# A change to a kernel

A Trainium2 kernel in Tile for eight cores. Each change is traced through the code before it is run; then its result is given, and at the end why.

## The inputs

From the reference program:

~~~python
kernel_name = 'mk_decoder_postln_d1_seqx_r8_54f964'
~~~

The reference program's inputs, by name, type and shape, before any split over the cores:

~~~text
x: bfloat16 [8, 128, 512]
ctx_4096: bfloat16 [8, 128, 512]
L0_attn_w_qkv: bfloat16 [512, 6144]
L0_attn_w_o: bfloat16 [4096, 512]
L0_xattn_Wq: bfloat16 [512, 4096]
L0_xattn_Wk: bfloat16 [512, 1024]
L0_xattn_Wv: bfloat16 [512, 1024]
L0_xattn_Wo: bfloat16 [4096, 512]
L0_xattn_q_norm_w: bfloat16 [128]
L0_xattn_k_norm_w: bfloat16 [128]
L0_ffn_w1q: bfloat16 [1376, 128]
L0_ffn_a1: bfloat16 [2, 512]
L0_ffn_b1: bfloat16 [1376, 2]
L0_ffn_w3q: bfloat16 [1376, 128]
L0_ffn_a3: bfloat16 [2, 512]
L0_ffn_b3: bfloat16 [1376, 2]
L0_ffn_w2q: bfloat16 [512, 344]
L0_ffn_a2: bfloat16 [2, 1376]
L0_ffn_b2: bfloat16 [512, 2]
~~~

## The kernel

This version passes the check below. Lines that stand in the diff are not repeated here, as marked.

~~~python
import numpy as np
import concourse.bass as bass
from concourse import mybir
from concourse.replica_groups import get_hbm_peer
A = mybir.ActivationFunctionType
ALU = mybir.AluOpType
AX = mybir.AxisListType
BF = mybir.dt.bfloat16
F32 = mybir.dt.float32
ALL = [list(range(8))]
NH, NKV, D, S, H = 32, 8, 128, 128, 512
# ... lines 12 to 18 stand in the diff
    return {
        "x": m,
        "ctx_4096": m,
        "L0_attn_w_o": ("hbm", None),
        "L0_xattn_Wq": (None, "hbm"),
        "L0_xattn_Wk": (None, "hbm"),
        "L0_xattn_Wv": (None, "hbm"),
        "L0_xattn_Wo": ("hbm", None),
    }
def kernel(tc, ins, outs):
    nc = tc.nc
    V, SC, G, PE, SP = nc.vector, nc.scalar, nc.gpsimd, nc.tensor, nc.sync
    pos = np.arange(S)
    rel = pos[:, None] - pos[None, :]
    dist = np.where(rel >= 0, np.sqrt(np.maximum(rel, 0)), 1e30).astype(np.float32)
    dist2 = np.stack([dist, dist / 16.0]).astype(np.float32)
    slopes = [float(2.0 ** (-(h + 1) / 4.0)) for h in range(16)]
    dist_d = nc.inline_tensor(dist2, name="dist_tab")
    ident_d = nc.inline_tensor(np.eye(128, dtype=np.float32), name="ident_tab")
    with (
        tc.sbuf_pool(name="const", bufs=1) as cp,
        tc.sbuf_pool(name="w", bufs=1) as wp,
        tc.sbuf_pool(name="act", bufs=1) as ap,
        tc.sbuf_pool(name="rot", bufs=2) as rp,
        tc.sbuf_pool(name="small", bufs=4) as sp,
        tc.psum_pool(name="pj", bufs=2) as pj,
        tc.psum_pool(name="psc", bufs=3) as psc,
        tc.psum_pool(name="ppt", bufs=1) as ppt,
        tc.psum_pool(name="ppv", bufs=1) as ppv,
        tc.psum_pool(name="pacc", bufs=1) as pacc,
    ):
        rcv = [ap.tile([128, 512], BF, name=f"rcv{i}") for i in range(2)]
        rch = [ap.tile([HT, 512], BF, name=f"rch{i}") for i in range(2)]
        rco = [ap.tile([HT, 512], F32, name=f"rco{i}") for i in range(2)]
        every = [ap.tile([HT, 8, 512], BF, name=f"every{i}") for i in range(2)]
        shared = [t[:] for t in rcv + rch + rco + every]
        with tc.collective(replica_groups=ALL, shared_outs=shared, sems=6) as cc:
            body(tc, ins, outs, cc, rcv, rch, rco, every, cp, wp, ap, rp, sp, pj, psc, ppt, ppv, pacc,
                 dist_d, ident_d, slopes)
def body(tc, ins, outs, cc, rcv, rch, rco, every, cp, wp, ap, rp, sp, pj, psc, ppt, ppv, pacc,
# ... lines 59 to 65 stand in the diff
    ident_f = cp.tile([128, 128], F32, name="ident_f")
    SC.dma_start(out=ident_f[:], in_=ident_d[:])
    SC.dma_start(out=xb[0][:], in_=ins["x"][0])
    dist_s = cp.tile([128, 128], F32, name="dist_s")
    wqkv = ins["L0_attn_w_qkv"].rearrange("(k p) c -> p k c", p=128)
    wod = ins["L0_attn_w_o"].rearrange("(h p) c -> p h c", p=128)
    swkv = [wp.tile([128, 4, 2, 256], BF, name=f"swkv{i}") for i in range(2)]
    swq, swo, xwq, xwo = [None] * 4, [None] * 4, [None] * 4, [None] * 4
    def wtile():
        return wp.tile([128, 4, 512], BF, name="wt", bufs=12)
    def load_skv(i, j):
        SP.dma_start(out=swkv[i][:, :, j, :], in_=wqkv[:, :, bass.ds(par * 512 + (4096 + 1024 * j + 256 * i), 256)])
    def load_sq(g):
        swq[g] = wtile()
        SP.dma_start(out=swq[g][:], in_=wqkv[:, :, bass.ds(par * 2048 + 512 * g, 512)])
    def load_so(g):
        swo[g] = wtile()
        SP.dma_start(out=swo[g][:], in_=wod[:, 4 * g : 4 * g + 4, :])
    load_skv(0, 0)
    load_sq(0)
    load_skv(0, 1)
    SP.dma_start(out=dist_s[:], in_=dist_d.rearrange("t p f -> p t f")[:, bass.ds(par, 1), :])
# ... lines 88 to 97 stand in the diff
    for b in range(2):
        SP.dma_start(out=cb[b][:], in_=ins["ctx_4096"][b])
    wk = wp.tile([128, 4, 512], BF, name="wk")
    SP.dma_start(out=wk[:], in_=ins["L0_xattn_Wk"].rearrange("(k p) c -> p k c", p=128))
    wv = wp.tile([128, 4, 512], BF, name="wv")
    SP.dma_start(out=wv[:], in_=ins["L0_xattn_Wv"].rearrange("(k p) c -> p k c", p=128))
    nw = sp.tile([128, 2], BF, name="nw", bufs=1)
    SP.dma_start(out=nw[:, 0:1], in_=ins["L0_xattn_q_norm_w"].rearrange("(p o) -> p o", o=1))
    SP.dma_start(out=nw[:, 1:2], in_=ins["L0_xattn_k_norm_w"].rearrange("(p o) -> p o", o=1))
    wqd = ins["L0_xattn_Wq"].rearrange("(k p) c -> p k c", p=128)
    wo2d = ins["L0_xattn_Wo"].rearrange("(h p) c -> p h c", p=128)
    for g in range(4):
        xwq[g] = wtile()
        SP.dma_start(out=xwq[g][:], in_=wqd[:, :, 512 * g : 512 * g + 512])
        xwo[g] = wtile()
        SP.dma_start(out=xwo[g][:], in_=wo2d[:, 4 * g : 4 * g + 4, :])
    fw, fbT = {}, {}
    fbx = wp.tile([4, 2, 1376], BF, name="fbx")
    G.memset(fbx[:], 0.0)
    for i, n in enumerate(("1", "3")):
        t = wp.tile([128, 4, 3, 128], BF, name=f"fw{n}")
        src = ins[f"L0_ffn_w{n}q"].rearrange("(c h) k -> h c k", c=4)
        for j in range(3):
            SP.dma_start(out=t[0 : FR[j], :, j, :], in_=src[j * 128 : j * 128 + FR[j]])
        fw[n] = t
        with nc.allow_non_contiguous_dma(reason="transposed low-rank factor"):
            SP.dma_start(out=fbx[2 * i : 2 * i + 2, i, :], in_=ins[f"L0_ffn_b{n}"].rearrange("h r -> r h"))
        fbT[n] = i
    fw2 = wp.tile([128, 4, CH], BF, name="fw2")
    SP.dma_start(out=fw2[:], in_=ins["L0_ffn_w2q"].rearrange("(c p) k -> p c k", p=128))
    b2T = wp.tile([2, 512], BF, name="b2T")
    a13 = wp.tile([4, 512], BF, name="a13")
    a2 = wp.tile([2, 1376], BF, name="a2")
    with nc.allow_non_contiguous_dma(reason="transposed low-rank factor"):
        SP.dma_start(out=b2T[:], in_=ins["L0_ffn_b2"].rearrange("d r -> r d"))
    SP.dma_start(out=a13[0:2, :], in_=ins["L0_ffn_a1"][:, :])
    SP.dma_start(out=a13[2:4, :], in_=ins["L0_ffn_a3"][:, :])
    SP.dma_start(out=a2[:], in_=ins["L0_ffn_a2"][:, :])
    ident = cp.tile([128, 128], BF, name="ident")
# ... lines 137 to 150 stand in the diff
            G.tensor_scalar(out=bias[g][:, h * 128 : h * 128 + 128], in0=dist_s[:],
                            scalar1=-slopes[4 * g + h], scalar2=1.0, op0=ALU.mult, op1=ALU.mult)
    def transpose4(src, dst, n=128):
        ps = ppt.tile([128, 4, n], BF, name="pt")
        for k in range(4):
            PE.transpose(ps[:, k, :], src[:, k * 128 : k * 128 + 128], ident[0:n, 0:n])
        V.tensor_copy(out=dst[:], in_=ps[:].rearrange("p a b -> p (a b)"))
    def peers(sem, inc, acquire, sends):
        for arm in tc.SwitchCoreId([mybir.EngineType.Pool], n=128):
            p = get_hbm_peer(arm.pa)
            sends(arm.logical % 2, p.peer_pid, p.peer_routing_id, p.peer_dma_mask, arm.pa)
        cc.wait_inc(sem, inc, acquire=acquire)
    def allreduce_send(i, src, dst):
        def f(h, pid, rid, mask, pa):
            cc.remote_dma(dst[:], src[:], remote_sem=cc.sems[i], pid=pid, routing_id=rid, dma_engine_mask=mask)
        peers(cc.sems[i], 16, [dst[:]], f)
    def scatter_send(i, src, own, dst, dsto):
        def f(h, pid, rid, mask, pa):
            o = (1 - h) * HT
            cc.remote_dma(dst[:], src[o : o + HT, :], remote_sem=cc.sems[i], pid=pid, routing_id=rid, dma_engine_mask=mask)
            o = h * HT
            cc.remote_dma(dsto[:], own[o : o + HT, :], remote_sem=cc.sems[i], pid=pa.pnc, routing_id=pa.rid,
                          dma_engine_mask=mask)
        peers(cc.sems[i], 32, [dst[:], dsto[:]], f)
    xT = [ap.tile([128, 512], BF, name=f"xT{b}") for b in range(2)]
# ... lines 176 to 185 stand in the diff
            for k in range(4):
                PE.matmul(ps[:, j * 128 : j * 128 + 128], w[:, k, 0, j * 128 : j * 128 + 128],
                          xT[b][:, k * 128 : k * 128 + 128], start=k == 0, stop=k == 3)
        for k in range(4):
# ... lines 190 to 270 stand in the diff
            PE.matmul(ps[:], src[:, k * 128 : k * 128 + 128], wk[:, k, :], start=k == 0, stop=k == 3)
        kn = rp.tile([128, 4, 128], BF, name="kn")
# ... lines 273 to 532 stand in the diff
~~~

## The check

Each version is built for the chip and then run in the instruction-level simulator with its race detector on. The run must end, and the outputs must be finite and agree with the reference within bounds. A version can fail by a data race, a semaphore race, a deadlock, NaN or inf, wrong values, a read of memory that it has not written, or a refusal by the build. The simulator fills memory that was never written with NaN and refuses most reads of bytes that still belong to an earlier tile. Tile gives a tile its slot at its first write; tiles of one tag take their slots in the order in which the code first writes them, while other ready work may be reordered; a deadlock over slots is found when the kernel is built. The race detector takes semaphore waits and drains, with what follows from them, as order. Queue order serves between TensorE's matmuls and transposes, except in the row-tile case below; on another engine it does not order a compute instruction's write after an earlier compute instruction's read, whatever the distance. It also counts as data races, when nothing orders them, two engines on one PSUM bank and 32-partition quadrant, reads included; two matmuls from different row tiles of one tiling mode into one bank and quadrant; and two Pool instructions in which different Q7 cores both read or both write the same 16 partitions, the cores being counted from each operand's start partition. A wait on an engine's compute instruction covers its earlier compute instructions. Most reads of SBUF or PSUM bytes last written under another tensor's name are refused, padding included.

## Change 1, to the kernel above

~~~diff
--- before.py
+++ after.py
@@ -12,7 +12,7 @@
 FR = (128, 128, 88)
 CH = 344
 HT = 64
-SELF = [(0, 0), (1, 0), (0, 1), (1, 1), (0, 2), (0, 3), (1, 2), (1, 3)]
+SELF = [(0, 0), (0, 1), (1, 0), (0, 2), (0, 3), (1, 1), (1, 2), (1, 3)]
 CROSS = [(0, 0), (0, 1), (0, 2), (0, 3), (1, 0), (1, 1), (1, 2), (1, 3)]
 def input_shard_spec():
     m = (("core_a", "core_b"), None, None)
@@ -59,7 +59,7 @@
          dist_d, ident_d, slopes):
     nc = tc.nc
     V, SC, G, PE, SP = nc.vector, nc.scalar, nc.gpsimd, nc.tensor, nc.sync
-    SC.preload_act_table_set("natural_log_exp_and_others")
+    SC.preload_act_table_set("exp_and_others")
     par = SP.partition_id() % 2
     xb = [ap.tile([128, 512], BF, name=f"xb{b}") for b in range(2)]
     cb = [ap.tile([128, 512], BF, name=f"cb{b}") for b in range(2)]
@@ -88,10 +88,10 @@
     SP.dma_start(out=xb[1][:], in_=ins["x"][1])
     load_sq(1)
     load_so(0)
+    load_so(1)
     load_skv(1, 0)
+    load_sq(2)
     load_skv(1, 1)
-    load_sq(2)
-    load_so(1)
     load_sq(3)
     load_so(2)
     load_so(3)
@@ -137,14 +137,6 @@
     V.tensor_copy(out=ident[:], in_=ident_f[:])
     ones = cp.tile([128, 1], BF, name="ones")
     V.memset(ones[:], 1.0)
-    epsln = cp.tile([128, 1], F32, name="epsln")
-    V.memset(epsln[:], 1e-5)
-    epsrms = cp.tile([128, 1], F32, name="epsrms")
-    V.memset(epsrms[:], 1e-6)
-    lnsc = cp.tile([128, 1], F32, name="lnsc")
-    V.memset(lnsc[:], float(-0.5 * np.log(128.0)))
-    one_f = cp.tile([128, 1], F32, name="one_f")
-    V.memset(one_f[:], 1.0)
     bias = [ap.tile([128, 512], F32, name=f"bias{g}") for g in range(4)]
     for g in range(4):
         for h in range(4):
@@ -176,10 +168,15 @@
     cT = [ap.tile([128, 512], BF, name=f"cT{b}") for b in range(2)]
     x1 = [ap.tile([128, 512], BF, name=f"x1{b}") for b in range(2)]
     x1T = [ap.tile([128, 512], BF, name=f"x1T{b}") for b in range(2)]
+    x2 = [ap.tile([HT, 512], BF, name=f"x2{b}") for b in range(2)]
     U = [dict() for _ in range(16)]
+    UNITS = SELF + CROSS
     kvs = {}
     acc = {}
-    def s_kv(b, i):
+    SCL = float(D ** -0.5)
+    def rsqrt(out, in_, eps):
+        G.tensor_scalar(out=out, in0=in_, scalar1=eps, scalar2=-0.5, op0=ALU.add, op1=ALU.pow)
+    def kv(b, i):
         ps = pj.tile([128, 512], F32, name="pj")
         w = swkv[i]
         for j in range(2):
@@ -190,81 +187,172 @@
             PE.matmul(ps[:, 256:512], xT[b][:, k * 128 : k * 128 + 128], w[:, k, 1, :], start=k == 0, stop=k == 3)
         kvs[b, i] = rp.tile([128, 512], BF, name="skv", bufs=4)
         V.tensor_copy(out=kvs[b, i][:], in_=ps[:])
-    def qproj(u, w, src, scale):
+    def Q(t):
+        b, g = UNITS[t]
+        w, src = (swq[g], xT[b]) if t < 8 else (xwq[g], x1T[b])
         ps = pj.tile([128, 512], F32, name="pj")
         for h in range(4):
             for k in range(4):
                 PE.matmul(ps[:, h * 128 : h * 128 + 128], w[:, k, h * 128 : h * 128 + 128],
                           src[:, k * 128 : k * 128 + 128], start=k == 0, stop=k == 3)
+        U[t]["qps"] = ps
+    def qe(t):
+        u = U[t]
         u["qT"] = rp.tile([128, 512], BF, name="qT", bufs=3)
-        SC.activation(out=u["qT"][:], in_=ps[:], func=A.Copy, scale=scale)
-    def s_scores(t):
-        u, (b, g) = U[t], SELF[t]
-        kT = kvs[b, g // 2][:, (g % 2) * 128 : (g % 2) * 128 + 128]
-        ps = psc.tile([128, 512], F32, name="sc")
+        SC.activation(out=u["qT"][:], in_=u["qps"][:], func=A.Copy, scale=SCL if t < 8 else 1.0)
+        if t >= 8:
+            u["sq"] = rp.tile([128, 512], BF, name="qsq")
+            V.tensor_tensor(out=u["sq"][:], in0=u["qT"][:], in1=u["qT"][:], op=ALU.mult)
+    def ss(t):
+        u = U[t]
+        pss = pj.tile([128, 4], F32, name="pj")
         for h in range(4):
-            PE.matmul(ps[:, h * 128 : h * 128 + 128], u["qT"][:, h * 128 : h * 128 + 128], kT, start=True, stop=True)
-        sb = rp.tile([128, 4, 128], F32, name="sb")
-        V.tensor_tensor(out=sb[:].rearrange("p a b -> p (a b)"), in0=ps[:], in1=bias[g][:], op=ALU.add)
-        nm = sp.tile([128, 4], F32, name="nm")
-        V.tensor_reduce(out=nm[:], in_=sb[:], axis=AX.X, op=ALU.max, negate=True)
-        P = rp.tile([128, 4, 128], BF, name="P")
-        sm = sp.tile([128, 4], F32, name="sm")
-        for h in range(4):
-            SC.activation(out=P[:, h, :], in_=sb[:, h, :], func=A.Exp,
-                          bias=nm[:, h : h + 1], accum_out=sm[:, h : h + 1])
-        r = sp.tile([128, 4], F32, name="r")
-        V.reciprocal(out=r[:], in_=sm[:])
-        u["Pn"] = rp.tile([128, 4, 128], BF, name="Pn")
-        G.tensor_tensor(out=u["Pn"][:], in0=P[:], in1=r[:].unsqueeze(2).broadcast_to([128, 4, 128]), op=ALU.mult)
-    def s_T(t):
+            PE.matmul(pss[:, h : h + 1], u["sq"][:, h * 128 : h * 128 + 128], ones[:], start=True, stop=True)
+        sss = sp.tile([128, 4], F32, name="sss")
+        V.tensor_copy(out=sss[:], in_=pss[:])
+        u["rq"] = sp.tile([128, 4], F32, name="rq")
+        rsqrt(u["rq"][:], sss[:], 128e-6)
+    def Sc(t):
+        u, (b, g) = U[t], UNITS[t]
+        u["sm"] = sp.tile([128, 4], F32, name="sm")
+        u["r"] = sp.tile([128, 4], F32, name="r")
+        u["nm"] = sp.tile([128, 4], F32, name="nm")
+        if t < 8:
+            kT = kvs[b, g // 2][:, (g % 2) * 128 : (g % 2) * 128 + 128]
+            ps = psc.tile([128, 512], F32, name="sc")
+            for h in range(4):
+                PE.matmul(ps[:, h * 128 : h * 128 + 128], u["qT"][:, h * 128 : h * 128 + 128], kT, start=True, stop=True)
+            u["sb"] = rp.tile([128, 4, 128], F32, name="sb")
+            V.tensor_tensor(out=u["sb"][:].rearrange("p a b -> p (a b)"), in0=ps[:], in1=bias[g][:], op=ALU.add)
+            V.tensor_reduce(out=u["nm"][:], in_=u["sb"][:], axis=AX.X, op=ALU.max, negate=True)
+            u["P"] = rp.tile([128, 4, 128], BF, name="P")
+            return
+        u["bs"] = sp.tile([128, 4], F32, name="bs")
+        u["sc"] = []
+        for i in range(2):
+            ps = psc.tile([128, 2, 256], F32, name="sc")
+            for j in range(2):
+                h = 2 * i + j
+                PE.matmul(ps[:, j, :], u["qT"][:, h * 128 : h * 128 + 128], kTx[b][:, g, :], start=True, stop=True)
+            u["sc"].append(ps)
+        for i in range(2):
+            a, e = 2 * i, 2 * i + 2
+            V.tensor_reduce(out=u["nm"][:, a:e], in_=u["sc"][i][:], axis=AX.X, op=ALU.max, negate=True)
+            V.tensor_tensor(out=u["bs"][:, a:e], in0=u["nm"][:, a:e], in1=u["rq"][:, a:e], op=ALU.mult)
+        u["P"] = rp.tile([128, 4, 256], BF, name="P")
+    def ex(t, i):
         u = U[t]
-        pt = ppt.tile([128, 512], BF, name="pt")
-        for h in range(4):
-            PE.transpose(pt[:, h * 128 : h * 128 + 128], u["Pn"][:, h, :], ident[:])
-        u["PT"] = rp.tile([128, 512], BF, name="PT")
-        V.tensor_copy(out=u["PT"][:], in_=pt[:])
-    def s_PV(t):
-        u, (b, g) = U[t], SELF[t]
-        vv = kvs[b, g // 2][:, 256 + (g % 2) * 128 : 384 + (g % 2) * 128]
+        for j in range(2):
+            h = 2 * i + j
+            if t < 8:
+                SC.activation(out=u["P"][:, h, :], in_=u["sb"][:, h, :], func=A.Exp,
+                              bias=u["nm"][:, h : h + 1], accum_out=u["sm"][:, h : h + 1])
+            else:
+                SC.activation(out=u["P"][:, h, :], in_=u["sc"][i][:, j, :], func=A.Exp, bias=u["bs"][:, h : h + 1],
+                              scale=u["rq"][:, h : h + 1], accum_out=u["sm"][:, h : h + 1])
+    def rc(t, i):
+        u = U[t]
+        n = 128 if t < 8 else 256
+        a, e = (2 * i, 2 * i + 2) if t >= 8 else (0, 4)
+        if t < 8 and i == 0:
+            return
+        if "Pn" not in u:
+            u["Pn"] = rp.tile([128, 4, n], BF, name="Pn")
+        V.reciprocal(out=u["r"][:, a:e], in_=u["sm"][:, a:e])
+        G.tensor_tensor(out=u["Pn"][:, a:e, :], in0=u["P"][:, a:e, :],
+                        in1=u["r"][:, a:e].unsqueeze(2).broadcast_to([128, e - a, n]), op=ALU.mult)
+    def T(t):
+        u = U[t]
+        if t < 8:
+            pt = ppt.tile([128, 512], BF, name="pt")
+            for h in range(4):
+                PE.transpose(pt[:, h * 128 : h * 128 + 128], u["Pn"][:, h, :], ident[:])
+            u["PT"] = rp.tile([128, 512], BF, name="PT")
+        else:
+            pt = ppt.tile([128, 2, 2, 2, 128], BF, name="pt")
+            u["PT"] = rp.tile([128, 2, 2, 256], BF, name="PT")
+            for i in range(2):
+                for kb in range(2):
+                    for j in range(2):
+                        PE.transpose(pt[:, i, kb, j, :], u["Pn"][:, 2 * i + j, kb * 128 : kb * 128 + 128], ident[:])
+        u["pt"] = pt
+    def te(t, i):
+        u = U[t]
+        if t < 8:
+            if i == 0:
+                V.tensor_copy(out=u["PT"][:], in_=u["pt"][:])
+        else:
+            V.tensor_copy(out=u["PT"][:, i].rearrange("p a b -> p (a b)"),
+                          in_=u["pt"][:, i].rearrange("p a b c -> p (a b c)"))
+    def PV(t):
+        u, (b, g) = U[t], UNITS[t]
         pv = ppv.tile([128, 512], F32, name="pv")
-        PE.matmul(pv[:], vv, u["PT"][:], start=True, stop=True)
+        if t < 8:
+            vv = kvs[b, g // 2][:, 256 + (g % 2) * 128 : 384 + (g % 2) * 128]
+            PE.matmul(pv[:], vv, u["PT"][:], start=True, stop=True)
+        else:
+            for i in range(2):
+                for kb in range(2):
+                    PE.matmul(pv[:, i * 256 : i * 256 + 256], vx[b][:, kb, g * 128 : g * 128 + 128],
+                              u["PT"][:, i, kb, :], start=kb == 0, stop=kb == 1)
         u["oT"] = rp.tile([128, 512], BF, name="oT")
         SC.activation(out=u["oT"][:], in_=pv[:], func=A.Copy)
-    def oproj(a, u, w, first, last):
+    def O(t):
+        b, g = UNITS[t]
+        w = swo[g] if t < 8 else xwo[g]
+        if g == 0:
+            acc[b] = psc.tile([128, 512], F32, name="sc") if t < 8 and b == 1 else pacc.tile([128, 512], F32, name="acc")
         for h in range(4):
-            PE.matmul(a[:], u["oT"][:, h * 128 : h * 128 + 128], w[:, h, :],
-                      start=first and h == 0, stop=last and h == 3)
-    def s_O(t):
-        b, g = SELF[t]
-        if g == 0:
-            acc[b] = pacc.tile([128, 512], F32, name="acc") if b == 0 else psc.tile([128, 512], F32, name="sc")
-        oproj(acc[b], U[t], swo[g], g == 0, g == 3)
-    def norm(t, out, n):
+            PE.matmul(acc[b][:], U[t]["oT"][:, h * 128 : h * 128 + 128], w[:, h, :],
+                      start=g == 0 and h == 0, stop=g == 3 and h == 3)
+    L = [dict() for _ in range(6)]
+    def nstat(k, n):
+        l = L[k]
         st = sp.tile([128, 6], F32, name="st")
-        V.bn_stats(out=st[0:n], in_=t[0:n])
-        mv = sp.tile([128, 2], F32, name="mv")
-        V.bn_aggr(out=mv[0:n], in_=st[0:n])
-        l = sp.tile([128, 1], F32, name="lnl")
-        SC.activation(out=l[0:n], in_=mv[0:n, 1:2], func=A.Ln, bias=epsln[0:n])
-        rs = sp.tile([128, 1], F32, name="lnr")
-        SC.activation(out=rs[0:n], in_=l[0:n], func=A.Exp, scale=-0.5)
-        V.tensor_scalar(out=out[:], in0=t[0:n], scalar1=mv[0:n, 0:1], scalar2=rs[0:n],
+        V.bn_stats(out=st[0:n], in_=l["z"][0:n])
+        l["mv"] = sp.tile([128, 2], F32, name="mv")
+        V.bn_aggr(out=l["mv"][0:n], in_=st[0:n])
+        l["rs"] = sp.tile([128, 1], F32, name="lnr")
+        rsqrt(l["rs"][0:n], l["mv"][0:n, 1:2], 1e-5)
+    def nout(k, n, out):
+        l = L[k]
+        V.tensor_scalar(out=out[:], in0=l["z"][0:n], scalar1=l["mv"][0:n, 0:1], scalar2=l["rs"][0:n],
                         op0=ALU.subtract, op1=ALU.mult)
-    def ln1(b):
-        snd = ap.tile([128, 512], BF, name="snd", bufs=2)
-        SC.activation(out=snd[:], in_=acc[b][:], func=A.Copy)
-        t = ap.tile([128, 512], F32, name="lnt", bufs=2)
-        V.tensor_tensor(out=t[:], in0=acc[b][:], in1=xb[b][:], op=ALU.add)
-        allreduce_send(b, snd, rcv[b])
-        V.tensor_tensor(out=t[:], in0=t[:], in1=rcv[b][:], op=ALU.add)
-        norm(t, x1[b], 128)
+    def red_out(k):
+        l, b = L[k], k % 2
+        l["snd"] = ap.tile([128, 512], BF, name="snd", bufs=2)
+        SC.activation(out=l["snd"][:], in_=acc[b][:], func=A.Copy)
+        l["t"] = ap.tile([128, 512], F32, name="lnt", bufs=2)
+        V.tensor_tensor(out=l["t"][:], in0=acc[b][:], in1=(xb if k < 2 else x1)[b][:], op=ALU.add)
+    def red_send(k):
+        l, b = L[k], k % 2
+        if k < 2:
+            allreduce_send(k, l["snd"], rcv[b])
+        else:
+            scatter_send(k, l["snd"], l["t"], rch[b], rco[b])
+    def red_in(k):
+        l, b = L[k], k % 2
+        if k < 2:
+            l["z"] = l["t"]
+            V.tensor_tensor(out=l["z"][:], in0=l["t"][:], in1=rcv[b][:], op=ALU.add)
+            nstat(k, 128)
+        else:
+            l["z"] = ap.tile([HT, 512], F32, name="lnz", bufs=2)
+            V.tensor_tensor(out=l["z"][:], in0=rco[b][:], in1=rch[b][:], op=ALU.add)
+            nstat(k, HT)
+    def red_norm(k):
+        if k < 2:
+            nout(k, 128, x1[k])
+        else:
+            nout(k, HT, x2[k - 2])
     wqk = sp.tile([128, 1], F32, name="wqk", bufs=1)
-    V.tensor_tensor(out=wqk[:], in0=nw[:, 0:1], in1=nw[:, 1:2], op=ALU.mult)
     kTx = [ap.tile([128, 4, 256], BF, name=f"kTx{b}") for b in range(2)]
     vx = [ap.tile([128, 2, 512], BF, name=f"vx{b}") for b in range(2)]
-    kns = {}
-    def x_k(b, t):
+    K = {}
+    def norm_weights():
+        V.tensor_tensor(out=wqk[:], in0=nw[:, 0:1], in1=nw[:, 1:2], op=ALU.mult)
+        V.tensor_scalar(out=wqk[:], in0=wqk[:], scalar1=float(np.sqrt(128.0)), scalar2=None, op0=ALU.mult)
+    def xk(b, t):
         src = (cT, x1T)[t][b]
         ps = pj.tile([128, 512], F32, name="pj")
         for k in range(4):
@@ -273,260 +361,255 @@
         SC.activation(out=kn[:].rearrange("p a b -> p (a b)"), in_=ps[:], func=A.Copy)
         sq = rp.tile([128, 4, 128], BF, name="ksq", bufs=1)
         V.tensor_tensor(out=sq[:], in0=kn[:], in1=kn[:], op=ALU.mult)
-        ss = sp.tile([128, 4], F32, name="kss")
-        V.tensor_reduce(out=ss[:], in_=sq[:], axis=AX.X, op=ALU.add)
-        l = sp.tile([128, 4], F32, name="kl")
-        SC.activation(out=l[:], in_=ss[:], func=A.Ln, scale=1.0 / 128, bias=epsrms[:])
+        s = sp.tile([128, 4], F32, name="kss")
+        V.tensor_reduce(out=s[:], in_=sq[:], axis=AX.X, op=ALU.add)
+        K[b, t] = (kn, s)
+    def xkk(b, t):
+        kn, s = K[b, t]
         rk = sp.tile([128, 4], F32, name="rk")
-        SC.activation(out=rk[:], in_=l[:], func=A.Exp, scale=-0.5)
+        rsqrt(rk[:], s[:], 128e-6)
         kk = rp.tile([128, 4, 128], BF, name="kk")
         G.tensor_tensor(out=kk[:], in0=kn[:], in1=rk[:].unsqueeze(2).broadcast_to([128, 4, 128]), op=ALU.mult)
-        kns[b, t] = kk
-    def x_kT(b, t):
+        K[b, t] = kk
+    def xkT(b, t):
         pt = ppt.tile([128, 512], BF, name="pt")
         for h in range(4):
-            PE.transpose(pt[:, h * 128 : h * 128 + 128], kns[b, t][:, h, :], ident[:])
+            PE.transpose(pt[:, h * 128 : h * 128 + 128], K[b, t][:, h, :], ident[:])
         V.tensor_scalar(out=kTx[b][:, :, t * 128 : t * 128 + 128],
                         in0=pt[:].rearrange("p (a b) -> p a b", b=128),
                         scalar1=wqk[:], scalar2=None, op0=ALU.mult)
-    def x_v(b, t):
+    def xv(b, t):
         src = (cT, x1T)[t][b]
         ps = pj.tile([128, 512], F32, name="pj")
         for k in range(4):
             PE.matmul(ps[:], src[:, k * 128 : k * 128 + 128], wv[:, k, :], start=k == 0, stop=k == 3)
         SC.activation(out=vx[b][:, t, :], in_=ps[:], func=A.Copy)
-    def x_q(t):
-        b, g = CROSS[t - 8]
-        u = U[t]
-        qproj(u, xwq[g], x1T[b], 1.0)
-        u["sq"] = rp.tile([128, 512], BF, name="qsq")
-        V.tensor_tensor(out=u["sq"][:], in0=u["qT"][:], in1=u["qT"][:], op=ALU.mult)
-    def x_ss(t):
-        u = U[t]
-        pss = pj.tile([128, 4], F32, name="pj")
-        for h in range(4):
-            PE.matmul(pss[:, h : h + 1], u["sq"][:, h * 128 : h * 128 + 128], ones[:], start=True, stop=True)
-        l = sp.tile([128, 4], F32, name="ql")
-        SC.activation(out=l[:], in_=pss[:], func=A.Ln, scale=1.0 / 128, bias=epsrms[:])
-        u["rq"] = sp.tile([128, 4], F32, name="rq")
-        SC.activation(out=u["rq"][:], in_=l[:], func=A.Exp, scale=-0.5, bias=lnsc[:])
-    def x_scores(t):
-        b, g = CROSS[t - 8]
-        u = U[t]
-        sc = []
-        for i in range(2):
-            ps = psc.tile([128, 2, 256], F32, name="sc")
-            for j in range(2):
-                h = 2 * i + j
-                PE.matmul(ps[:, j, :], u["qT"][:, h * 128 : h * 128 + 128], kTx[b][:, g, :], start=True, stop=True)
-            sc.append(ps)
-        P = rp.tile([128, 4, 256], BF, name="P")
-        u["Pn"] = rp.tile([128, 4, 256], BF, name="Pn")
-        sm = sp.tile([128, 4], F32, name="sm")
-        nm = sp.tile([128, 4], F32, name="nm")
-        bs = sp.tile([128, 4], F32, name="bs")
-        r = sp.tile([128, 4], F32, name="r")
-        rq = u["rq"]
-        for i in range(2):
-            a, e = 2 * i, 2 * i + 2
-            ps = sc[i]
-            V.tensor_reduce(out=nm[:, a:e], in_=ps[:], axis=AX.X, op=ALU.max, negate=True)
-            V.tensor_tensor(out=bs[:, a:e], in0=nm[:, a:e], in1=rq[:, a:e], op=ALU.mult)
-            for j in range(2):
-                h = a + j
-                SC.activation(out=P[:, h, :], in_=ps[:, j, :], func=A.Exp, bias=bs[:, h : h + 1],
-                              scale=rq[:, h : h + 1], accum_out=sm[:, h : h + 1])
-            V.reciprocal(out=r[:, a:e], in_=sm[:, a:e])
-            G.tensor_tensor(out=u["Pn"][:, a:e, :], in0=P[:, a:e, :],
-                            in1=r[:, a:e].unsqueeze(2).broadcast_to([128, 2, 256]), op=ALU.mult)
-    def x_T(t):
-        u = U[t]
-        pt = ppt.tile([128, 2, 2, 2, 128], BF, name="pt")
-        u["PT"] = rp.tile([128, 2, 2, 256], BF, name="PT")
-        for i in range(2):
-            for kb in range(2):
-                for j in range(2):
-                    PE.transpose(pt[:, i, kb, j, :], u["Pn"][:, 2 * i + j, kb * 128 : kb * 128 + 128], ident[:])
-        for i in range(2):
-            V.tensor_copy(out=u["PT"][:, i].rearrange("p a b -> p (a b)"),
-                          in_=pt[:, i].rearrange("p a b c -> p (a b c)"))
-    def x_PV(t):
-        b, g = CROSS[t - 8]
-        u = U[t]
-        pv = ppv.tile([128, 512], F32, name="pv")
-        u["oT"] = rp.tile([128, 512], BF, name="oT")
-        for i in range(2):
-            for kb in range(2):
-                PE.matmul(pv[:, i * 256 : i * 256 + 256], vx[b][:, kb, g * 128 : g * 128 + 128], u["PT"][:, i, kb, :],
-                          start=kb == 0, stop=kb == 1)
-        V.tensor_copy(out=u["oT"][:], in_=pv[:])
-    def x_O(t):
-        b, g = CROSS[t - 8]
-        if g == 0:
-            acc[b] = pacc.tile([128, 512], F32, name="acc")
-        oproj(acc[b], U[t], xwo[g], g == 0, g == 3)
-    x2 = [ap.tile([HT, 512], BF, name=f"x2{b}") for b in range(2)]
-    def ln2(b):
-        snd = ap.tile([128, 512], BF, name="snd", bufs=2)
-        SC.activation(out=snd[:], in_=acc[b][:], func=A.Copy)
-        t = ap.tile([128, 512], F32, name="lnt", bufs=2)
-        V.tensor_tensor(out=t[:], in0=acc[b][:], in1=x1[b][:], op=ALU.add)
-        scatter_send(2 + b, snd, t, rch[b], rco[b])
-        z = ap.tile([HT, 512], F32, name="lnz", bufs=1)
-        V.tensor_tensor(out=z[:], in0=rco[b][:], in1=rch[b][:], op=ALU.add)
-        norm(z, x2[b], HT)
     fwT = {n: ap.tile([128, 4, 3, 128], BF, name=f"fwT{n}") for n in ("1", "3")}
     w2T = ap.tile([128, 3, 512], BF, name="w2T")
     a13T = ap.tile([128, 4, 4], BF, name="a13T")
     a2T = ap.tile([128, 4, 3, 2], BF, name="a2T")
-    def prep_w(n, c):
-        pt = psc.tile([128, 3, 128], BF, name="sc")
+    def prep_w(n, c, pool, tag):
+        pt = pool.tile([128, 3, 128], BF, name=tag)
         for j in range(3):
             PE.transpose(pt[:, j, 0 : FR[j]], fw[n][0 : FR[j], c, j, :], ident[0 : FR[j], 0 : FR[j]])
-        SC.activation(out=fwT[n][:, c, 0:2, :], in_=pt[:, 0:2, :], func=A.Copy)
-        SC.activation(out=fwT[n][:, c, 2, 0:88], in_=pt[:, 2, 0:88], func=A.Copy)
-    def prep_w2(j):
-        pt = pj.tile([128, 512], BF, name="pj")
+        V.tensor_copy(out=fwT[n][:, c, 0:2, :], in_=pt[:, 0:2, :])
+        V.tensor_copy(out=fwT[n][:, c, 2, 0:88], in_=pt[:, 2, 0:88])
+    def prep_w2(j, pool, tag):
+        pt = pool.tile([128, 512], BF, name=tag)
         for c in range(4):
             PE.transpose(pt[0 : FR[j], c * 128 : c * 128 + 128], fw2[:, c, j * 128 : j * 128 + FR[j]], ident[:])
-        SC.activation(out=w2T[0 : FR[j], j, :], in_=pt[0 : FR[j], :], func=A.Copy)
-    def prep_a():
-        pt = ppt.tile([128, 4, 4], BF, name="pt")
+        V.tensor_copy(out=w2T[0 : FR[j], j, :], in_=pt[0 : FR[j], :])
+    def prep_a(pool, tag):
+        pt = pool.tile([128, 4, 4], BF, name=tag)
         for k in range(4):
             PE.transpose(pt[:, k, :], a13[:, k * 128 : k * 128 + 128], ident[0:4, 0:4])
         V.tensor_copy(out=a13T[:], in_=pt[:])
-        pt = ppt.tile([128, 4, 3, 2], BF, name="pt")
+        pt = pool.tile([128, 4, 3, 2], BF, name=tag)
         for c in range(4):
             for j in range(3):
                 o = c * CH + j * 128
                 PE.transpose(pt[0 : FR[j], c, j, :], a2[:, o : o + FR[j]], ident[0:2, 0:2])
         V.tensor_copy(out=a2T[:, :, 0:2, :], in_=pt[:, :, 0:2, :])
         V.tensor_copy(out=a2T[0:88, :, 2, :], in_=pt[0:88, :, 2, :])
-    def ffn(b):
-        x2T = ap.tile([128, 4 * HT], BF, name="x2T", bufs=1)
-        transpose4(x2[b], x2T, HT)
+    F = [dict(), dict()]
+    def f_in(b):
+        f = F[b]
         pf = pj.tile([128, HT], F32, name="pj")
         for k in range(4):
             PE.matmul(pf[:], x2[b][:, k * 128 : k * 128 + 128], ident[0:HT, 0:HT], start=k == 0, stop=k == 3)
-        xf = ap.tile([128, HT], BF, name="xf", bufs=1)
-        V.tensor_copy(out=xf[:], in_=pf[:])
+        f["xf"] = ap.tile([128, HT], BF, name="xf", bufs=2)
+        SC.activation(out=f["xf"][:], in_=pf[:], func=A.Copy)
+        x2T = ap.tile([128, 4 * HT], BF, name="x2T", bufs=1)
+        transpose4(x2[b], x2T, HT)
         pl = pj.tile([4, HT], F32, name="pj")
         for k in range(4):
             PE.matmul(pl[:], a13T[:, k, :], x2T[:, k * HT : k * HT + HT], start=k == 0, stop=k == 3)
-        t13 = ap.tile([4, HT], BF, name="t13", bufs=1)
-        V.tensor_scalar(out=t13[:], in0=pl[:], scalar1=0.5, scalar2=None, op0=ALU.mult)
-        py = pacc.tile([HT, 512], F32, name="acc")
+        f["t13"] = ap.tile([4, HT], BF, name="t13", bufs=2)
+        V.tensor_scalar(out=f["t13"][:], in0=pl[:], scalar1=0.5, scalar2=None, op0=ALU.mult)
+    def f_h(b, j):
+        f = F[b]
+        n = FR[j]
+        ps = psc.tile([128, 2, 4, HT], F32, name="sc")
+        for i, m in enumerate(("1", "3")):
+            for c in range(4):
+                o = c * CH + j * 128
+                PE.matmul(ps[0:n, i, c, :], fwT[m][:, c, j, 0:n], f["xf"][:], start=True, stop=False)
+                PE.matmul(ps[0:n, i, c, :], fbx[:, i, o : o + n], f["t13"][:], start=False, stop=True)
+        f["ps", j] = ps
+    def f_act(b, j):
+        f = F[b]
+        n, ps = FR[j], f["ps", j]
+        e = rp.tile([128, 4, HT], F32, name="fe", bufs=3)
+        SC.activation(out=e[0:n], in_=ps[0:n, 0], func=A.Tanh, scale=0.5)
+        V.scalar_tensor_tensor(out=e[0:n], in0=e[0:n], scalar=1.0, in1=ps[0:n, 0], op0=ALU.add, op1=ALU.mult)
+        gg = rp.tile([128, 4, HT], BF, name="gg", bufs=3)
+        V.scalar_tensor_tensor(out=gg[0:n], in0=e[0:n], scalar=0.5, in1=ps[0:n, 1], op0=ALU.mult, op1=ALU.mult)
+        g2 = rp.tile([128, 2, HT], BF, name="g2", bufs=3)
+        V.tensor_tensor(out=g2[0:n], in0=gg[0:n, 0:2, :], in1=gg[0:n, 2:4, :], op=ALU.add)
+        gf = rp.tile([128, HT], BF, name="gf", bufs=3)
+        V.tensor_tensor(out=gf[0:n], in0=g2[0:n, 0, :], in1=g2[0:n, 1, :], op=ALU.add)
+        f["g", j] = (gg, gf)
+    def f_y(b):
+        f = F[b]
+        py = pj.tile([HT, 512], F32, name="pj")
         pl2 = ppv.tile([2, HT], F32, name="pv")
         for j in range(3):
             n = FR[j]
-            ph = {}
-            for m, pool, tag in (("1", psc, "sc"), ("3", psc, "sc")):
-                ps = pool.tile([128, 4, HT], F32, name=tag)
-                for c in range(4):
-                    o = c * CH + j * 128
-                    PE.matmul(ps[0:n, c, :], fwT[m][:, c, j, 0:n], xf[:], start=True, stop=False)
-                    PE.matmul(ps[0:n, c, :], fbx[:, fbT[m], o : o + n], t13[:], start=False, stop=True)
-                ph[m] = ps
-            e = rp.tile([128, 4, HT], F32, name="fe")
-            SC.activation(out=e[0:n], in_=ph["1"][0:n], func=A.Exp, scale=-1.0)
-            SC.activation(out=e[0:n], in_=e[0:n], func=A.Ln, bias=one_f[0:n])
-            SC.activation(out=e[0:n], in_=e[0:n], func=A.Exp, scale=-1.0)
-            V.tensor_tensor(out=e[0:n], in0=e[0:n], in1=ph["1"][0:n], op=ALU.mult)
-            gg = rp.tile([128, 4, HT], BF, name="gg")
-            V.tensor_tensor(out=gg[0:n], in0=e[0:n], in1=ph["3"][0:n], op=ALU.mult)
+            gg, gf = f["g", j]
             for c in range(4):
                 PE.matmul(pl2[:], a2T[0:n, c, j, :], gg[0:n, c, :], start=j == 0 and c == 0, stop=j == 2 and c == 3)
-            g2 = rp.tile([128, 2, HT], BF, name="g2")
-            V.tensor_tensor(out=g2[0:n], in0=gg[0:n, 0:2, :], in1=gg[0:n, 2:4, :], op=ALU.add)
-            gf = rp.tile([128, HT], BF, name="gf")
-            V.tensor_tensor(out=gf[0:n], in0=g2[0:n, 0, :], in1=g2[0:n, 1, :], op=ALU.add)
             PE.matmul(py[:], gf[0:n], w2T[0:n, j, :], start=j == 0, stop=False)
-        t2 = ap.tile([2, HT], BF, name="t2", bufs=1)
+        t2 = ap.tile([2, HT], BF, name="t2", bufs=2)
         V.tensor_scalar(out=t2[:], in0=pl2[:], scalar1=0.5, scalar2=None, op0=ALU.mult)
         PE.matmul(py[:], t2[:], b2T[:], start=False, stop=True)
-        z = ap.tile([HT, 512], F32, name="lnz", bufs=1)
-        V.tensor_tensor(out=z[:], in0=py[:], in1=x2[b][:], op=ALU.add)
+        L[4 + b]["z"] = ap.tile([HT, 512], F32, name="lnz", bufs=2)
+        V.tensor_tensor(out=L[4 + b]["z"][:], in0=py[:], in1=x2[b][:], op=ALU.add)
+    def f_out(b):
+        nstat(4 + b, HT)
         y = ap.tile([HT, 512], BF, name="y", bufs=2)
-        norm(z, y, HT)
+        nout(4 + b, HT, y)
         inc = cc.remote_dma_broadcast_einops(every[b][:], y[:], remote_sem=cc.sems[4 + b], repeat="R p f -> S p R f")
         cc.wait_inc(cc.sems[4 + b], inc, acquire=[every[b][:]])
         od = outs[0].rearrange("(i b) (h p) f -> b h p i f", b=2, h=2)
         ev = every[b][:].rearrange("p (i h) f -> p h i f", h=2)
         for h in range(2):
             SP.dma_start(out=od[b, h], in_=ev[:, h])
-    def s_q(t):
-        b, g = SELF[t]
-        qproj(U[t], swq[g], xT[b], float(D ** -0.5))
-    with tc.manual_schedule(engines={mybir.EngineType.PE}):
+    E = mybir.EngineType
+    with tc.manual_schedule(engines={E.PE, E.Activation, E.DVE, E.Pool}):
         transpose4(xb[0], xT[0])
-        s_kv(0, 0)
-        s_q(0)
+        kv(0, 0)
+        Q(0)
+        qe(0)
         transpose4(xb[1], xT[1])
-        for t in range(10):
-            if t < 8:
-                s_scores(t)
+        KV = {2: (1, 0), 3: (0, 1), 6: (1, 1)}
+        for t in range(8):
+            Sc(t)
+            if t + 1 in KV:
+                kv(*KV[t + 1])
             if t + 1 < 8:
-                b, g = SELF[t + 1]
-                if g % 2 == 0:
-                    s_kv(b, g // 2)
-                s_q(t + 1)
+                Q(t + 1)
             if t == 7:
+                xk(0, 0)
+            ex(t, 0)
+            if t >= 1:
+                T(t - 1)
+                te(t - 1, 0)
+            if t + 1 < 8:
+                qe(t + 1)
+            ex(t, 1)
+            if t >= 2:
+                O(t - 2)
+            if t == 7:
+                red_in(0)
+                xv(0, 0)
+                xkk(0, 0)
+            rc(t, 1)
+            if t == 7:
+                red_norm(0)
+            if t >= 1:
+                PV(t - 1)
+            if t == 6:
+                red_out(0)
+                red_send(0)
+                norm_weights()
                 transpose4(cb[0], cT[0])
-                x_k(0, 0)
-                x_v(0, 0)
-            if 1 <= t < 9:
-                s_T(t - 1)
-            if t >= 2:
-                s_O(t - 2)
-                if SELF[t - 2] == (0, 3):
-                    ln1(0)
-                if SELF[t - 2] == (1, 3):
-                    ln1(1)
-            if 1 <= t < 9:
-                s_PV(t - 1)
-            if t == 7:
-                x_kT(0, 0)
                 transpose4(cb[1], cT[1])
-                x_k(1, 0)
-            if t == 8:
-                x_v(1, 0)
-                x_kT(1, 0)
+        xkT(0, 0)
+        O(6)
+        T(7)
+        te(7, 0)
         transpose4(x1[0], x1T[0])
-        x_k(0, 1)
-        x_q(8)
-        x_v(0, 1)
-        x_ss(8)
-        x_kT(0, 1)
+        PV(7)
+        xk(0, 1)
+        Q(8)
+        qe(8)
+        O(7)
+        xkk(0, 1)
+        red_out(1)
+        xv(0, 1)
+        red_send(1)
+        ss(8)
+        xkT(0, 1)
+        Q(9)
         for t in range(8, 18):
             if t < 16:
-                x_scores(t)
-            if t + 1 < 16:
-                x_q(t + 1)
+                Sc(t)
+            if 9 <= t < 15:
+                Q(t + 1)
+            if t == 8:
+                xk(1, 0)
+                ex(t, 0)
+                rc(t, 0)
+                qe(9)
+                ex(t, 1)
+                rc(t, 1)
+                xv(1, 0)
+                xkk(1, 0)
+                ss(9)
+                red_in(1)
+                red_norm(1)
+                xkT(1, 0)
+                continue
+            if t < 16:
+                ex(t, 0)
+            if t == 15:
+                for c in range(3):
+                    prep_w("1", c, psc if c == 0 else pj, "sc" if c == 0 else "pj")
+            if t < 17:
+                T(t - 1)
+                te(t - 1, 0)
+                if t < 16:
+                    rc(t, 0)
+                te(t - 1, 1)
+            if t < 15:
+                qe(t + 1)
+            if t < 16:
+                ex(t, 1)
+            if t >= 10:
+                O(t - 2)
+            if t == 17:
+                red_out(3)
+                red_send(3)
+            if t < 15:
+                ss(t + 1)
+            if t < 16:
+                rc(t, 1)
+            if t < 17:
+                PV(t - 1)
             if t == 9:
                 transpose4(x1[1], x1T[1])
-                x_k(1, 1)
+                xk(1, 1)
             if t == 10:
-                x_v(1, 1)
-                x_kT(1, 1)
+                xkk(1, 1)
+                xv(1, 1)
+                xkT(1, 1)
+            if t == 13:
+                red_out(2)
+                red_send(2)
+            if t == 14:
+                red_in(2)
+                red_norm(2)
+            if t == 15:
+                prep_w("1", 3, pj, "pj")
+                for c in range(4):
+                    prep_w("3", c, pj, "pj")
+                for j in range(3):
+                    prep_w2(j, pj, "pj")
+                prep_a(pj, "pj")
             if t == 16:
-                for n in ("1", "3"):
-                    for c in range(4):
-                        prep_w(n, c)
-            if 9 <= t < 17:
-                x_T(t - 1)
-            if t >= 10:
-                x_O(t - 2)
-                if CROSS[t - 10] == (0, 3):
-                    ln2(0)
-                if CROSS[t - 10] == (1, 3):
-                    ln2(1)
-            if t + 1 < 16:
-                x_ss(t + 1)
-            if 9 <= t < 17:
-                x_PV(t - 1)
-            if t == 16:
+                f_in(0)
                 for j in range(3):
-                    prep_w2(j)
-                prep_a()
-        ffn(0)
-        ffn(1)
+                    f_h(0, j)
+        for j in range(3):
+            f_act(0, j)
+        f_y(0)
+        red_in(3)
+        red_norm(3)
+        f_out(0)
+        f_in(1)
+        for j in range(3):
+            f_h(1, j)
+        for j in range(3):
+            f_act(1, j)
+        f_y(1)
+        f_out(1)
~~~

### Trace

1. Hunks in order.
 - SELF is permuted; the table preload becomes `exp_and_others`.
 - Load order: so(1) moves earlier, and sq(2) goes ahead of skv(1,1) (tag `wt`, 12 slots).
 - Constants epsln, epsrms, lnsc, one_f go.
 - `rsqrt` on Pool with `ALU.pow`; units split into Q, qe, ss, Sc, ex, rc, T, te, PV, O (tags pj, sc, pt, pv, acc, qT, P, Pn, PT, oT).
 - Norm and exchange split into red_out, red_send, red_in, red_norm; `lnz` gets two slots.
 - Cross k/v: wqk gains sqrt(128). Prep takes a pool argument and copies on DVE.
 - FFN split into f_in, f_h, f_act, f_y, f_out; Tanh replaces Exp/Ln/Exp; py moves from acc to pj.
 - Manual order now covers PE, Activation, DVE and Pool, with a new loop.

2. Do any removed names survive? epsln, epsrms, lnsc and one_f were bias operands of the Ln/Exp chains, and every such chain in the shown region is replaced. `x2` is now declared earlier. fbT is still filled, though f_h uses index i, which agrees (0 for "1", 1 for "3").

3. Does each self unit find its k/v? SELF is t0 (0,0), t1 (0,1), t2 (1,0), t3 (0,2), t4 (0,3), t5 (1,1), t6 (1,2), t7 (1,3). `KV = {2: (1, 0), 3: (0, 1), 6: (1, 1)}` runs at iterations 1, 2 and 5. Unit 2 needs kvs[1,0], unit 3 needs kvs[0,1], unit 6 needs kvs[1,1]; each is issued one iteration earlier. Four skv slots hold all four.

4. With four engines fixed to code order, does any first write need a slot whose last reader is emitted later? Such a case could be a cycle.
 - pj (2): at t=1, kv is evacuated at once by DVE and Q(2) is held until qe(2). At t=7, xk(0,0) and xv(0,0) are each copied at once. Before the cross loop: xk(0,1), Q(8) with qe(8), xv(0,1), ss(8), then Q(9) is held. Inside t=8, xk(1,0) takes the other slot, which ss(8)'s `V.tensor_copy(out=sss[:]` has freed in code; qe(9) precedes xv(1,0). At t=9, Q(10), qe(10), ss(10), xk(1,1) hold at most two.
 - sc (3): acc[1] is taken by O(2) at t=4 and held to red_out(1), leaving two slots for Sc, whose only PSUM reader is the add directly after it. red_out(1) precedes Sc(8). Cross Sc(t) takes two, and those of t-1 were read by ex(t-1) earlier.
 At t=15 two are in use and prep_w("1",0) takes the third. At t=16 f_h(0,0..2) takes all three, after ex(15,1) and the prep copies. f_h(1,·) follows f_act(0,·).
 - acc (1): O(0) at t=2, freed by red_out(0) at t=6 after O(4), which is (0,3). O(8) at t=10; O(11) at t=13 then red_out(2); O(12) at t=14; red_out(3) at t=17 after O(15).
 - pt and pv (1 each): T is followed by te. transpose4 and xkT evacuate at once. PV's ACT copy precedes the next PV, and pl2 comes after PV(15).
 No such case appears among the PSUM tags.

5. The same question for SBUF tags. P(t) needs P(t-2), read by rc(t-2). Pn(t) needs T(t-2), emitted in iteration t-1. PT(t-1) needs PV(t-3), iteration t-2. oT(t-1) needs O(t-3), iteration t-1. qT has three slots with at most two live. kn: at most two live, and xkk comes before the third.
 lnz is first written in the order red_in(2), f_y(0), red_in(3), f_y(1). red_in(3) needs the slot read by red_norm(2) at t=14; f_y(1) needs one read by red_norm(3) or f_out(0), both earlier. gg, gf, g2 and fe have three slots for three j, and f_y(0) precedes f_act(1,0).

6. Weights: sixteen `wt` tiles in twelve slots. Writes 13 to 16 are xwq2, xwo2, xwq3, xwo3. In code order the oldest four are sq0, sq1, so0, so1, last read by Q(2), Q(5), O(2), O(5); O(5) is at t=7. xwq2 is first used in Q(10) at t=9. Loads behind them on SP are FFN factors, first used at t=15. nw and cb precede them. No cycle follows.

7. Exchanges on Pool: red_send(0) at t=6 sends, then waits; a core's peer reaches its send without needing this core's later work. sems 0 to 3 each serve one exchange and 4, 5 one broadcast each. red_in(k) always follows red_send(k): t=7 after t=6, t=8 after the pre-loop, t=14 after t=13, and the end after t=17. Whether the builder takes SwitchCoreId inside a Pool manual order is not shown.

8. Is `rsqrt` legal? Its inputs are sss, kss and mv, all SBUF; ss first copies pss out of PSUM, so Pool touches no PSUM. `op1=ALU.pow` on Pool: the Trainium skill does not say whether Pool has this ALU operation. This is a residual build risk. All operands start at partition 0, so the Q7 split agrees between instructions.

9. Values. Old rq is exp(-0.5 ln(ss/128+1e-6) - 0.5 ln 128) = (ss+128e-6)^-0.5, as new. Old rk is sqrt(128)(ss+128e-6)^-0.5; the factor moves into wqk through norm_weights at t=6, before xkT(0,0). LayerNorm is (var+1e-5)^-0.5. Silu is x(1+tanh(x/2))/2; e=(tanh+1)x, then 0.5·e·x3 agrees. SCL still applies only to t<8.

10. Coverage of the cross loop. T(8) at t=9, T(15) at t=16; O(8) at t=10, O(15) at t=17; PV(8) at t=9. The `continue` at t=8 skips work for unit 7, done before the loop, and calls for units 8 and 9 that the t=8 block has already made. kTx[1] and vx[1] second halves come at t=10, before Sc(12) and PV(12). x1T[1] at t=9 follows red_norm(1) at t=8; Q(12) is at t=11. x2[0] is ready at t=14 and x2[1] before f_in(1).

11. PSUM content and banks. f_h's tile is 2·4·64·4 = 2048 bytes, one bank; each start clears bits, but every group closes before the next opens, so finished sums keep their data. py and pl2 interleave in separate banks. Prep copies read only written ranges: `pt[:, 2, 0:88]`, `pt[0 : FR[j], :]`, `pt[0:88, :, 2, :]`. The second prep_a tile is likewise read by written rows.
 In f_act, ACT's Tanh and the first DVE op share a bank, and the e dependency orders them. The second DVE op follows on the same engine. red_out has ACT and DVE reading acc's bank within one tile, which Tile's bank tracking serializes. Each DVE instruction has one PSUM tensor at most: e with ps, rq with nm, xb with acc.

12. Tables: Exp, Tanh and Copy are together in `exp_and_others`, as the Trainium skill's page "ScalarE: Activation LUTs" lists exp and tanh there and copy in every set. SBUF growth is a few KiB for fe, gg, g2, gf, lnz, xf.

13. No fault was found on the printed lines. The riskiest new access is the three-slot `sc` hold by f_h at t=16, closed by ex(15,1) and the prep_w copy being emitted earlier. The remaining doubt lies in the Pool pow and in manual order around the exchanges. The forecast is that the version passes.

Verdict before the run: it passes the check (chance of passing: 76 in 100).

### Result

The version was refused by the build.

~~~text
AssertionError: tensor_scalar on nc.gpsimd: op0=add and op1=pow must each be one of bypass, add, subtract, mult, max, min, is_equal, is_gt, is_ge, is_le, is_lt, the Pool engine's TENSOR_SCALAR op set (neuron-cc: NCC_IXCG966 "Instruction engine check failed (Pool)"; a bit-vector op pair is a Vector-engine-only form there, NCC_IBIR766). not_equal and the bit-vector ops run on nc.vector.tensor_scalar; divide, pow, mod and abs_max on neither engine's tensor_scalar
~~~

## Trying a fix

The message refuses a `tensor_scalar` on `nc.gpsimd` whose op1 is pow; its op0, add, is in the listed set. The only source is the change's helper `rsqrt`, which computes (x + eps)^-0.5 and serves `ss`, `nstat` and `xkk`. Step 8 left this pow as a doubt only. The message bars pow from both engines' `tensor_scalar`, so moving the line to V would not help. A repair needs the same power from accepted operations: Pool adds eps and multiplies by 1.0, then ScalarE takes Ln and Exp with scale -0.5, as the replaced code did. Mending the helper serves all three callers and needs no removed bias tile. No other printed line uses pow.

~~~diff
--- before.py
+++ after.py
@@ -176,5 +176,7 @@
     SCL = float(D ** -0.5)
     def rsqrt(out, in_, eps):
-        G.tensor_scalar(out=out, in0=in_, scalar1=eps, scalar2=-0.5, op0=ALU.add, op1=ALU.pow)
+        G.tensor_scalar(out=out, in0=in_, scalar1=eps, scalar2=1.0, op0=ALU.add, op1=ALU.mult)
+        SC.activation(out=out, in_=out, func=A.Ln)
+        SC.activation(out=out, in_=out, func=A.Exp, scale=-0.5)
     def kv(b, i):
         ps = pj.tile([128, 512], F32, name="pj")
~~~

Add and mult are both in the accepted Pool set, and exp(-0.5 ln(x + eps)) is the intended value. The helper gains two ScalarE instructions per call and no tile; each depends only on earlier code, so the manual order gains no cycle. Ln is not known to be in `exp_and_others`, so the build has to place table loads among Ln, Exp and Tanh. That, and faults which the early refusal hid, such as races or slot order, are the main risks. Chance of passing: 72 in 100.

The patched version passed the check.

The run confirms that the helper was the refused line and that the build accepts Ln, Exp and Tanh under the `exp_and_others` preload; the patched version was not run on a chip. The patch cures the fault. It gives up the change's root without Ln, and puts two more ScalarE instructions on each path. Passing eps as Ln's bias tile, as the earlier kernel did, would spare the Pool instruction.

## Why change 1 failed

The deciding rule is the message's own list: both operations of a Pool `tensor_scalar` must be in it, whatever the operands or the order of the program. Before the change the inverse roots were Ln and Exp activations on ScalarE, and the printed Pool `tensor_scalar` for `bias` used only `mult`. That kept these lines within the list.

On a chip. The build refuses this version, so no program exists and nothing reaches a chip.

The trace in hindsight. Step 8 had the right operand in hand, "`op1=ALU.pow` on Pool", and called it "a residual build risk". Step 13 then forecast a pass, so legality was assumed where nothing printed supported it. The printed code gave a cue: the only other Pool `tensor_scalar` shown uses `mult` twice. Every new inverse root, for LayerNorm, `rk` and `rq`, depends on the one line, so a refusal there stops the whole build.

Step 7 is also false where it says that Pool "sends, then waits". `cc.wait_inc` as used here only declares the count; later accesses to the `acquire` buffers wait for it, and Pool is not held. The absence of a cycle does not rest on that sentence.

The slot orders recounted in steps 4 to 6 agree with the code, and the patched version, which keeps them, was built and passed.

To carry over. When a change brings a new ALU operation to a Pool `tensor_scalar`, check both `op0` and `op1` against that instruction's own list, in which `pow` is absent. An operation whose legality nothing confirms should weigh against a pass when every path uses it.
